# A change to a kernel

A Trainium2 kernel in raw Bass. Each change is traced through the code before it is run; then its result is given, and at the end why.

## The inputs

From the reference program:

~~~python
kernel_name = 'mk_flamingo_gated_d1_seqx_r4_e28f19'
~~~

The reference program's inputs, by name, type and shape:

~~~text
x: float32 [4, 512, 512]
itok_BxS_13_99985: int32 [4, 512]
ctx_2048: float32 [4, 512, 512]
g_xattn: float32 [1]
g_ffn: float32 [1]
L0_ffn_gate_w: float32 [512, 1536]
L0_ffn_up_w: float32 [512, 1536]
L0_ffn_down_w: float32 [1536, 512]
L0_ffn_gate_scale: float32 [1536]
L0_ffn_up_scale: float32 [1536]
L0_ffn_down_scale: float32 [512]
~~~

## The kernel

This version passes the check below. Parts that the changes do not touch are left out, as marked.

~~~python
from contextlib import ExitStack
import concourse.bass as bass
from concourse import mybir
F32, F16, BF16, I32 = mybir.dt.float32, mybir.dt.float16, mybir.dt.bfloat16, mybir.dt.int32
ALU = mybir.AluOpType
ACT = mybir.ActivationFunctionType
AX = mybir.AxisListType
RMAX = bass.bass_isa.ReduceOp.max
ds = bass.ds
P = 128
LN_EPS = 1e-5
VOCAB, EXPERTS = 25000, 4
PER_EXPERT = VOCAB // EXPERTS
X_SCALE = 2.0 ** 11
POW2_MASK = 0x7F800000
FP8_STEP = 2.0 ** 20
FP8_FLOOR = FP8_STEP * 2.0 ** -6 * (1 + 2.0 ** -19)
def build(nc, x, token_ids, ctx, g_xattn, g_ffn, gate_w, up_w, down_w, gate_scale, up_scale, down_scale, out):
    B, S, D = x.shape
    TOK = B * S
    TILES = TOK // P
    E = ctx.shape[0]
    KC = D // P
    INNER = gate_w.shape[1]
    IC = INNER // P
    STEPS = TILES + E - 1
    GROUPS = TOK // 512
    TPG = TILES // GROUPS
    SLABS = 3 * IC
    EARLY = 21
    EARLY_NORMS = 18
    LATE_ORDER = ("g2", "d3", "g3", "d4", "g4", "g5", "d5", "g6", "g7", "d6", "d7", "d8", "d9", "d10", "d11")
    TURNS = {25: 11, 27: 12, 29: 13, 31: 14, 33: 15}
    STATS1_LEAD = 4
    STATS2_LAG = 6
    NORM2_LAG = 7
    X2_LAG = 8
    ROUNDS = TILES + STATS1_LEAD + STATS2_LAG
    PER_WORD = 8
    WORDS = -(-STEPS // PER_WORD)
    assert E == EXPERTS and KC == 4 and D == 512 and IC == 3 * KC and STEPS == 19
    x_rows = x.rearrange("b s d -> (b s) d")
    out_rows = out.rearrange("b s d -> (b s) d")
    ids_v = token_ids.rearrange("b s -> (b s)").rearrange("(p c) -> p c", c=TILES)
    ctx_v = ctx.rearrange("e (r p) d -> e p r d", p=P)
    gate_v = gate_w.rearrange("(k p) n -> p k n", p=P)
    up_v = up_w.rearrange("(k p) n -> p k n", p=P)
    down_v = down_w.rearrange("(k p) n -> p k n", p=P)
    with ExitStack() as stack:
        def sb(name, shape, dt):
            return stack.enter_context(nc.sbuf_tensor(name, shape, dt))
        def sem(name):
            return stack.enter_context(nc.semaphore(name))
        xs = sb("xs", [P, TILES, D], F32)
        M = sb("M", [P, E, 2, KC, 512], F16)
        X2 = sb("X2", [P, TILES, 2, KC, P], F16)
        W8 = sb("W8", [P, 3 * IC, 512], BF16)
        cs = sb("cs", [P, 2, KC, D], F32)
        ws = sb("ws", [P, 4, 512], F32)
        w_big = sb("w_big", [P, 4, 512], F32)
        w_sum = sb("w_sum", [P, 512], F32)
        sq = sb("sq", [P, 2, 512], BF16)
        warm = sb("warm", [P, 1], F32)
        xn = sb("xn", [P, D], F32)
        x2n = sb("x2n", [P, 2, D], F32)
        x2rows = sb("x2rows", [P, 2, 2 * D], F16)
        hTh = sb("hTh", [P, 2, KC * P], F16)
        hTl = sb("hTl", [P, 2, KC * P], F16)
        silu_z = sb("silu_z", [P, 512], F32)
        h = sb("h", [P, 512], F32)
        sg = cs[:, 0, 0:2, :]
        fuse = cs[:, 0, 2:4, :]
        fh = cs[:, 1, 0:1, :].rearrange("p a n -> p (a n)").bitcast(F16).rearrange("p (b n) -> p b n", b=2)
        fl = cs[:, 1, 1:2, :].rearrange("p a n -> p (a n)").bitcast(F16).rearrange("p (b n) -> p b n", b=2)
        last_parts = w_sum[:].bitcast(F16).rearrange("p (b n) -> p b n", b=2)
        ident = sb("ident", [P, P], F32)
        zero = sb("zero", [P, P], F32)
        below = sb("below", [P, P], BF16)
        ones = sb("ones", [P, P], BF16)
        ones32 = sb("ones32", [P, P], F32)
        iota_q = sb("iota_q", [P, P], F16)
        tok_no = sb("tok_no", [P, TILES], F16)
        step128 = sb("step128", [P, STEPS], F32)
        step_pos = sb("step_pos", [P, STEPS], F32)
        ones64 = sb("ones64", [P, E * TILES], F32)
        ln_mul = sb("ln_mul", [P, 2, 2], F32)
        ln_half = sb("ln_half", [P, 1, 2], F32)
        mhalf = sb("mhalf", [P, IC], F32)
        ids = sb("ids", [P, TILES], I32)
        cge = sb("cge", [P, E + 1, TILES], F32)
        onehot = sb("onehot", [P, E * TILES], BF16)
        incl = sb("incl", [P, E * TILES], F32)
        base = sb("base", [P, E * TILES], F32)
        rank_e = sb("rank_e", [P, E * TILES], F32)
        rank_m = sb("rank_m", [P, E * TILES], F32)
        rank_f = sb("rank_f", [P, TILES], F32)
        rank_i = sb("rank_i", [P, TILES], I32)
        row_i = sb("row_i", [P, TILES], I32)
        tile_i = sb("tile_i", [P, TILES], I32)
        row_f = sb("row_f", [P, TILES], F32)
        tile_f = sb("tile_f", [P, TILES], F16)
        row_hot = sb("row_hot", [P, TILES, P], F16)
        tile_eq = sb("tile_eq", [P, TILES, TILES], F16)
        tile_tok = sb("tile_tok", [P, TILES, TILES], F16)
        order = sb("order", [P, TILES], I32)
        bound = sb("bound", [P, E - 1], F32)
        past = sb("past", [P, STEPS], F32)
        past2 = sb("past2", [P, STEPS], F32)
        e_of = sb("e_of", [P, STEPS + 1], F32)
        e_pairs = sb("e_pairs", [P, (STEPS + 1) // 2], F32)
        e_quads = sb("e_quads", [P, (STEPS + 1) // 4], F32)
        e_words = sb("e_words", [P, WORDS], F32)
        walk = sb("walk", [P, WORDS], I32)
        y_step = sb("y_step", [P, STEPS], F32)
        z_step = sb("z_step", [P, STEPS], F32)
        h_step = sb("h_step", [P, STEPS], F32)
        y_sums = sb("y_sums", [P, 2, STEPS], F32)
        y_all = sb("y_all", [P, STEPS], F32)
        step_hot = sb("step_hot", [P, E, STEPS], F32)
        step_sel = sb("step_sel", [P, 3, E, STEPS], F32)
        begun = sb("begun", [P, STEPS], F32)
        pos = sb("pos", [P, STEPS], F32)
        past_start = sb("past_start", [P, E - 1, STEPS], F32)
        cnt2 = sb("cnt2", [P, STEPS], F32)
        cnt3 = sb("cnt3", [P, STEPS], F32)
        mask = sb("mask", [P, STEPS], F32)
        gx = sb("gx", [P, 1], F32)
        gf = sb("gf", [P, 1], F32)
        tgx = sb("tgx", [P, 1], F32)
        tgf = sb("tgf", [P, 1], F32)
        tgx24 = sb("tgx24", [P, 1], F32)
        gs_rows = sb("gs_rows", [IC, P], F32)
        us_rows = sb("us_rows", [IC, P], F32)
        gs = sb("gs", [P, IC], F32)
        us = sb("us", [P, IC], F32)
        dsc = sb("dsc", [P, D], F32)
        dsb = sb("dsb", [P, D], F32)
        part_ssq = sb("part_ssq", [P, E + 1], F32)
        m_sum = sb("m_sum", [P, E], F32)
        half_exp = sb("half_exp", [P, E], I32)
        m_exp = sb("m_exp", [P, E], I32)
        m_scale = sb("m_scale", [P, E], F32)
        m_inv = sb("m_inv", [P, E], F32)
        m_inv2 = sb("m_inv2", [P, E], F32)
        z_scale = sb("z_scale", [P, E], F32)
        h_scale = sb("h_scale", [P, E], F32)
        y_scale = sb("y_scale", [P, E], F32)
        stats = sb("stats", [P, 4, 2, 6], F32)
        mv = sb("mv", [P, 4, 2, 2], F32)
        prep = sb("prep", [P, 4, 2, 2], F32)
        ln_tab = sb("ln_tab", [P, ROUNDS, 2, 2], F32)
        col_ssq = sb("col_ssq", [P, 2, IC], F32)
        late_norms = sb("late_norms", [P, 2 * KC * KC], F32)
        gu = sb("gu", [P, IC], F32)
        gu2 = sb("gu2", [P, IC], F32)
        nn = sb("nn", [P, IC], F32)
        b2 = sb("b2", [P, IC], F32)
        b2c = sb("b2c", [P, IC], F32)
        b_inv = sb("b_inv", [P, IC], F32)
        f_top = sb("f_top", [P, IC], F32)
        f_scale = sb("f_scale", [P, IC], F32)
        f_inv = sb("f_inv", [P, IC], F32)
        gate_mul = sb("gate_mul", [P, IC], F32)
        up_mul0 = sb("up_mul0", [P, IC], F32)
        up_mul = sb("up_mul", [P, IC], F32)
        bank = [stack.enter_context(nc.psum_tensor(f"bank{i}", [P, 512], F32)) for i in range(8)]
        Z = [bank[0], bank[5]]
        XT = [bank[2], bank[4]]
        HT, Y, M0_SUM, SMALL = bank[1], bank[3], bank[4], bank[6]
        MT_FIRST = [bank[5], bank[7], bank[0], bank[1]]
        ACC = [bank[0], bank[1], bank[2], bank[3]]
        GATE = [bank[5], bank[7]]
        UP = [bank[6], bank[4]]
        M_SUM = 192
        HOT = bank[7][:, 0:E * STEPS].rearrange("p (e s) -> p e s", e=E)
        consts = sem("consts")
        ids_in = sem("ids_in")
        params_in = sem("params_in")
        dsc_in = sem("dsc_in")
        ctx_in = [sem(f"ctx_in{e}") for e in range(E)]
        w_in = [sem(f"w_in{i}") for i in range(4)]
        sort_v = sem("sort_v")
        onehot_done = sem("onehot_done")
        counts_done = sem("counts_done")
        rank_read = sem("rank_read")
        place_done = sem("place_done")
        row_hot_done = sem("row_hot_done")
        last_hot_done = sem("last_hot_done")
        tile_eq_done = sem("tile_eq_done")
        tile_tok_done = sem("tile_tok_done")
        order_mm = sem("order_mm")
        order_done = sem("order_done")
        gathered = [sem(f"gathered{i}") for i in range(8)]
        mask_done = sem("mask_done")
        walk_done = sem("walk_done")
        scales_done = sem("scales_done")
        tanh_done = sem("tanh_done")
        gates_done = sem("gates_done")
        dsb_done = sem("dsb_done")
        ssq_done = sem("ssq_done")
        msum_done = sem("msum_done")
        mchain = sem("mchain")
        mscale_done = sem("mscale_done")
        minv2_done = sem("minv2_done")
        mT_done = sem("mT_done")
        mhi_done = sem("mhi_done")
        stats_done = sem("stats_done")
        aggregated = sem("aggregated")
        mv_done = sem("mv_done")
        ln_chain = sem("ln_chain")
        ln_done = sem("ln_done")
        ys_done = sem("ys_done")
        step_hot_done = sem("step_hot_done")
        step_sel_done = sem("step_sel_done")
        e_of_done = sem("e_of_done")
        mask_chain = sem("mask_chain")
        y_sel_done = sem("y_sel_done")
        y_sums_done = sem("y_sums_done")
        y_all_done = sem("y_all_done")
        mlow_pool = sem("mlow_pool")
        m_scaled = sem("m_scaled")
        zh_tables_done = sem("zh_tables_done")
        y_table_done = sem("y_table_done")
        m_split = sem("m_split")
        mlow_done = sem("mlow_done")
        m_in = sem("m_in")
        m_ready = sem("m_ready")
        xn_done = sem("xn_done")
        xT_done = sem("xT_done")
        xhi_done = sem("xhi_done")
        xlo_done = sem("xlo_done")
        z_done = sem("z_done")
        silu_done = sem("silu_done")
        h_done = sem("h_done")
        hT_done = sem("hT_done")
        hhi_done = sem("hhi_done")
        hlo_done = sem("hlo_done")
        y_done = sem("y_done")
        x1_done = sem("x1_done")
        x2n_done = sem("x2n_done")
        x2T_in = [sem("x2T_in0"), sem("x2T_in1")]
        x2lo_done = sem("x2lo_done")
        abs_done = sem("abs_done")
        big_done = sem("big_done")
        sum_done = sem("sum_done")
        q_done = sem("q_done")
        sq_done = sem("sq_done")
        scaled = sem("scaled")
        norm_read = sem("norm_read")
        norm_done = sem("norm_done")
        fchain = sem("fchain")
        norms_read = sem("norms_read")
        b2_done = sem("b2_done")
        pool_f = sem("pool_f")
        binv_done = sem("binv_done")
        fscale_done = sem("fscale_done")
        gate_done = sem("gate_done")
        up_done = sem("up_done")
        sg_done = sem("sg_done")
        fuse_done = sem("fuse_done")
        fh_done = sem("fh_done")
        fl_done = sem("fl_done")
        down_done = sem("down_done")
        acc_done = sem("acc_done")
        acc_free = sem("acc_free")
        half_gate = sem("half_gate")
        half_up = sem("half_up")
        half_sg = sem("half_sg")
        half_fuse = sem("half_fuse")
        half_fh = sem("half_fh")
        half_fl = sem("half_fl")
        added = sem("added")
        added_last = sem("added_last")
        stored = sem("stored")
        N_CONSTS = 17
        def expert_rows(e):
            if e < 2:
                return cs[:, e]
            return X2[:, KC * e:KC * e + KC].rearrange("p t a k i -> p t (a k i)").bitcast(F32)
        def expert_split(e):
            first = 12 + 2 * KC * (e - 1)
            return W8[:, first:first + 2 * KC, :].rearrange("p n i -> p (n i)").bitcast(F16).rearrange(
                "p (r a i) -> p r a i", r=KC, a=2)
        def slab_tile(g, t):
            v = X2[:, g * TPG + t] if isinstance(g, int) else X2[:, ds(g * TPG + t, 1)]
            pat = "p a k i -> p (a k i)" if isinstance(g, int) else "p t a k i -> p (t a k i)"
            return v.rearrange(pat).bitcast(F32)
        def x2_part(tile, part):
            return X2[:, tile, part]
        def x2_row(tile, part):
            return x2rows[:, tile % 2, part * D:(part + 1) * D]
        def x2_landed(engine, tile):
            for slot in range(2):
                engine.wait_ge(x2T_in[slot], 16 * ((tile - slot) // 2 + 1))
        def x_tile(tile, part, k):
            if isinstance(tile, int):
                return X2[:, tile, part, k, :]
            return X2[:, ds(tile, 1), part, k, :].rearrange("p t i -> p (t i)")
        def x2_group(g, part, k):
            if isinstance(g, int):
                return X2[:, g * TPG:(g + 1) * TPG, part, k, :]
            return X2[:, ds(g * TPG, TPG), part, k, :]
        def slab_slot(n):
            return n % 4
        def slab_turn(n):
            return sum(slab_slot(m) == slab_slot(n) for m in range(n + 1))
        def slab_before(n):
            return max((m for m in range(n) if slab_slot(m) == slab_slot(n)), default=None)
        def gu_slab(a, k):
            n = 2 * KC * a + k
            return n if n < EARLY_NORMS else EARLY + LATE_ORDER.index(f"g{k}")
        def down_slab(c):
            return EARLY_NORMS + c if EARLY_NORMS + c < EARLY else EARLY + LATE_ORDER.index(f"d{c}")
        def walk_words(engine):
            engine.wait_ge(walk_done, 1)
            return [None] * WORDS
        def load_word(engine, words, i):
            words[i] = engine.value_load(walk[0:1, i:i + 1], min_val=0, max_val=4 ** PER_WORD - 1)
        def expert_of(words, s):
            return (words[s // PER_WORD] >> (2 * (s % PER_WORD))) & 3
        def quantised(lo):
            return 0 if lo < 2 or lo >= STEPS - 1 else 2 if lo in (7, 9, 12, 14, 16) else 1
        def first_slab(lo):
            return sum(quantised(i) for i in range(lo))
        def slot_of(n, lo, i):
            return slab_slot(n) if isinstance(n, int) else (first_slab(lo) + i) % 2
        def slabs_of(s, lo):
            return [s - lo + first_slab(lo) + i for i in range(quantised(lo))]
        def squared_of(s, lo):
            return [s - lo + first_slab(lo - 2) + i for i in range(quantised(lo - 2))] if lo < STEPS - 1 else []
        def is_last_unit(g, c):
            return isinstance(g, int) and g == GROUPS - 1 and c == IC - 1
        def half_tokens(i):
            return slice(i * 2 * P, (i + 1) * 2 * P)
        def fuse_part(g, c, part):
            return last_parts[:, part, :] if is_last_unit(g, c) else (fh, fl)[part][:, c % 2, :]
        def xs_tile(tile):
            if isinstance(tile, int):
                return xs[:, tile, :]
            return xs[:, ds(tile, 1), :].rearrange("p a d -> p (a d)")
        def ln_col(r, which, i):
            if isinstance(r, int):
                return ln_tab[:, r, which, i:i + 1]
            return ln_tab[:, ds(r, 1), which, i:i + 1].rearrange("p a i -> p (a i)")
        block = stack.enter_context(nc.Block())
        @block.sync
        def _(sp):
# ... lines 348 to 368 left out
            def turn_expert(e):
# ... lines 370 to 376 left out
                sp.wait_ge(m_in, 16 * KC * e)
                sp.nop().then_inc(m_ready, 1)
            def turn_x2(tile):
                sp.wait_ge(x2lo_done, tile + 1)
                sp.dma_start_transpose(X2[:, tile].rearrange("p a k i -> p (a k) i"),
                                       x2rows[:, tile % 2, :]).then_inc(x2T_in[tile % 2], 16)
# ... lines 383 to 398 left out
        def _(pool):
# ... lines 400 to 424 left out
            def last_hot(c):
                return g.tensor_scalar(row_hot[:, c, :], iota_q[:], row_f[:, c:c + 1], None, ALU.is_equal)
# ... lines 427 to 434 left out
            def gather(t, done):
                g.indirect_dma_start(out=xs[:, t, :], out_offset=None, in_=x_rows[:],
                                     in_offset=bass.IndirectOffsetOnAxis(ap=order[:, t:t + 1], axis=0)
                                     ).then_inc(done, 16)
            def ln_scalars(r, slot, lo, hi):
                rr = slice(r, r + 1) if isinstance(r, int) else ds(r, 1)
                pool.wait_ge(mv_done, r + 1)
                g.tensor_tensor(ln_tab[:, rr, lo:hi, 0], prep[:, slot:slot + 1, lo:hi, 1], ln_half[:, :, lo:hi],
                                ALU.pow).then_inc(ln_chain, 1)
                pool.wait_ge(ln_chain, r + 1)
                g.tensor_tensor(ln_tab[:, rr, lo:hi, 1], prep[:, slot:slot + 1, lo:hi, 0], ln_tab[:, rr, lo:hi, 0],
                                ALU.mult).then_inc(ln_done, 1)
            starts = [base[:, e * TILES:e * TILES + 1] for e in range(1, E)]
            def mask_places():
                pool.wait_ge(e_of_done, 1)
                g.tensor_scalar(begun[:], e_of[:, 0:STEPS], -float(P), None, ALU.mult).then_inc(mask_chain, 1)
                pool.wait_ge(mask_chain, 1)
                g.tensor_tensor(pos[:], begun[:], step_pos[:], ALU.add).then_inc(mask_chain, 1)
            def mask_starts():
                pool.wait_ge(mask_chain, 2)
                for i in range(E - 1):
                    ins = g.tensor_scalar(past_start[:, i], pos[:], starts[i], None, ALU.is_ge)
                ins.then_inc(mask_chain, 1)
            def mask_last():
                pool.wait_ge(mask_chain, 3)
                g.tensor_tensor(cnt2[:], past_start[:, 0], past_start[:, 1], ALU.add).then_inc(mask_chain, 1)
                pool.wait_ge(mask_chain, 4)
                g.tensor_tensor(cnt3[:], cnt2[:], past_start[:, 2], ALU.add).then_inc(mask_chain, 1)
                pool.wait_ge(mask_chain, 5)
                g.tensor_tensor(begun[:], cnt3[:], e_of[:, 0:STEPS], ALU.subtract).then_inc(mask_chain, 1)
                pool.wait_ge(mask_chain, 6)
                g.tensor_scalar(mask[:], begun[:], 0.0, None, ALU.is_equal).then_inc(mask_done, 1)
# ... lines 467 to 490 left out
            def expert_low(e):
                pool.wait_ge(m_scaled, e - 1)
                for r in range(KC):
                    g.tensor_tensor(expert_split(e)[:, r, 1, :], expert_rows(e)[:, r, :], expert_split(e)[:, r, 0, :],
                                    ALU.subtract).then_inc(mlow_pool, 1)
# ... lines 496 to 511 left out
            def round_slab(n, slot):
                pool.wait_ge(big_done, n + 1)
                if not (isinstance(n, int) and n == 0):
                    pool.wait_ge(q_done, n)
                g.tensor_tensor(w_sum[:], ws[:, slot], w_big[:, slot], ALU.add).then_inc(sum_done, 1)
                pool.wait_ge(sum_done, n + 1)
                dst = W8[:, n, :] if isinstance(n, int) else W8[:, ds(n, 1), :].rearrange("p a n -> p (a n)")
                g.tensor_tensor(dst, w_sum[:], w_big[:, slot], ALU.subtract).then_inc(q_done, 1)
            def ffn_norm(i, lo, hi):
                pool.wait_ge(b2_done, i + 1)
                g.tensor_tensor(b_inv[:, lo:hi], b2c[:, lo:hi], mhalf[:, lo:hi], ALU.pow).then_inc(pool_f, 1)
                pool.wait_ge(pool_f, i + 1)
                g.tensor_scalar(f_top[:, lo:hi], b_inv[:, lo:hi], 2.0 ** 15 / 512, None,
                                ALU.mult).then_inc(binv_done, 1)
            def x2_low(tile):
                pool.wait_ge(x2n_done, tile + 1)
                g.tensor_tensor(x2_row(tile, 1), x2n[:, tile % 2, :], x2_row(tile, 0),
                                ALU.subtract).then_inc(x2lo_done, 1)
            def step(s, lo):
# ... lines 531 to 543 left out
                for i, n in enumerate(slabs):
                    if n == 12:
                        pool.wait_ge(m_ready, E)
                    round_slab(n, slot_of(n, lo, i))
                if 2 <= lo < 5:
# ... lines 549 to 572 left out
        def _(act):
# ... lines 574 to 583 left out
            def first_high():
                act.wait_ge(mscale_done, 1)
                for k in range(KC):
                    act.wait_ge(mT_done, k + 1)
                    a.activation(M[:, 0, 0, k, :], MT_FIRST[k][:], ACT.Identity,
                                 scale=m_scale[:, 0:1]).then_inc(mhi_done, 1)
            def expert_rows_high(e):
                act.wait_ge(mscale_done, 2 if e < E - 1 else 3)
                a.activation(expert_split(e)[:, :, 0, :], expert_rows(e), ACT.Copy,
                             scale=m_scale[:, e:e + 1]).then_inc(m_split, 1)
            def expert_rows_scaled(e):
                act.wait_ge(m_split, e)
                a.activation(expert_rows(e), expert_rows(e), ACT.Copy,
                             scale=m_scale[:, e:e + 1]).then_inc(m_scaled, 1)
            def normalise(tile):
                act.wait_ge(ln_done, tile + 1)
                if tile:
                    act.wait_ge(xT_done, tile)
                a.activation(xn[:], xs[:, tile, :], ACT.Identity, scale=ln_tab[:, tile, 0, 0:1],
                             bias=ln_tab[:, tile, 0, 1:2]).then_inc(xn_done, 1)
            def x_high(tile):
                act.wait_ge(xT_done, tile + 1)
                a.activation(x2_part(tile, 0), XT[tile % 2][:].rearrange("p (k i) -> p k i", k=KC),
                             ACT.Copy).then_inc(xhi_done, 1)
# ... lines 608 to 616 left out
            def slab_abs(n, slot, count, before):
                act.wait_ge(w_in[slot], 16 * count)
                if before is not None:
                    act.wait_ge(q_done, before + 1)
                a.activation(w_big[:, slot], ws[:, slot], ACT.Abs, scale=FP8_STEP).then_inc(abs_done, 1)
            def slab_square(n, slot, count):
                act.wait_ge(q_done, n + 1)
                if not (isinstance(count, int) and count < 2):
                    act.wait_ge(norm_done, count - 1)
                w = W8[:, n, :] if isinstance(n, int) else W8[:, ds(n, 1), :].rearrange("p a n -> p (a n)")
                a.activation(sq[:, slot, :], w, ACT.Square).then_inc(sq_done, 1)
            def scale_down(c):
                act.wait_ge(fscale_done, 1 + c // (2 * KC))
                act.wait_ge(q_done, down_slab(c) + 1)
                w = W8[:, down_slab(c), :]
                a.activation(w, w, ACT.Copy, scale=f_inv[:, c:c + 1]).then_inc(scaled, 1)
# ... lines 633 to 653 left out
            def h_high(s, lo):
                act.wait_ge(hT_done, s + 1)
                if lo >= 2:
                    act.wait_ge(y_done, s - 1)
                a.activation(hTh[:, lo % 2, :], HT[:], ACT.Copy).then_inc(hhi_done, 1)
# ... lines 659 to 693 left out
            def gate_silu(g, c):
                act.wait_ge(gate_done, g * IC + c + 1)
                if isinstance(g, int) and g == 0 and c == 0:
                    act.wait_ge(gates_done, 2)
                if not (isinstance(g, int) and g * IC + c < 2):
                    act.wait_ge(fuse_done, g * IC + c - 1)
                a.activation(sg[:, c % 2, :], GATE[c % 2][:], ACT.Silu,
                             scale=gate_mul[:, c:c + 1]).then_inc(sg_done, 1)
            def fuse_high(g, c):
                act.wait_ge(fuse_done, g * IC + c + 1)
                if not (isinstance(g, int) and g * IC + c < 2 or is_last_unit(g, c)):
                    act.wait_ge(down_done, g * IC + c - 1)
                a.activation(fuse_part(g, c, 0), fuse[:, c % 2, :], ACT.Copy).then_inc(fh_done, 1)
            def half_silu(i):
                c = IC - 1
                act.wait_ge(half_gate, i + 1)
                if i == 0:
                    act.wait_ge(fuse_done, (GROUPS - 1) * IC + c - 1)
                a.activation(sg[:, c % 2, half_tokens(i)], GATE[(c + i) % 2][:, half_tokens(i)], ACT.Silu,
                             scale=gate_mul[:, c:c + 1]).then_inc(half_sg, 1)
            def half_high(i):
                c = IC - 1
                act.wait_ge(half_fuse, i + 1)
                a.activation(last_parts[:, 0, half_tokens(i)], fuse[:, c % 2, half_tokens(i)],
                             ACT.Copy).then_inc(half_fh, 1)
            def late_abs(c):
                for n in range(EARLY + 2 * c, min(EARLY + 2 * c + 2, SLABS)):
                    slab_abs(n, slab_slot(n), slab_turn(n), slab_before(n))
            def late_second(c):
                if 4 <= c < 7:
                    for i in range(2):
                        n = gu_slab(2, 2 + 2 * (c - 4) + i)
                        slab_square(n, i, EARLY_NORMS + 2 * (c - 4) + i)
                if c >= 3:
                    scale_down(c)
            def late_norm(c):
                act.wait_ge(norm_done, EARLY_NORMS + 2 * (c - 4))
                a.activation(late_norms[:, 2 * KC * (c - 4):2 * KC * (c - 3)], GATE[(c + 1) % 2][:, 0:2 * KC],
                             ACT.Copy).then_inc(norm_read, 1)
# ... lines 733 to 742 left out
            def group(g, first, last):
                for c in range(2, IC - 1 if last else IC):
                    gate_silu(g, c)
                    if first and 5 <= c < 8:
                        late_norm(c)
                    if first:
# ... lines 749 to 767 left out
        def _(dve):
            v = nc.vector
            chained = [0]
            def link(ins, s_, count):
                count[0] += 1
                ins.then_inc(s_, 1)
                dve.wait_ge(s_, count[0])
# ... lines 775 to 802 left out
            def prepare(slot, lo, hi):
                v.scalar_tensor_tensor(out=prep[:, slot, lo:hi, 0], in0=mv[:, slot, lo:hi, 0], scalar=-1.0,
                                       in1=ln_mul[:, lo:hi, 0], op0=ALU.mult, op1=ALU.mult)
                v.scalar_tensor_tensor(out=prep[:, slot, lo:hi, 1], in0=mv[:, slot, lo:hi, 1], scalar=LN_EPS,
                                       in1=ln_mul[:, lo:hi, 1], op0=ALU.add, op1=ALU.mult).then_inc(mv_done, 1)
# ... lines 808 to 836 left out
            def copy_order():
                dve.wait_ge(order_mm, 1)
                v.tensor_copy(order[:], SMALL[:, 128:128 + TILES]).then_inc(order_done, 1)
            copy_order()
            expert_scales(0, 1)
            def first_low(chunks):
                for k in chunks:
                    dve.wait_ge(mhi_done, k + 1)
                    ins = v.scalar_tensor_tensor(out=M[:, 0, 1, k, :], in0=MT_FIRST[k][:], scalar=m_scale[:, 0:1],
                                                 in1=M[:, 0, 0, k, :], op0=ALU.mult, op1=ALU.subtract)
                    if k == KC - 1:
                        ins.then_inc(m_ready, 1)
            dve.wait_ge(mscale_done, 1)
            def step_no(ins):
                ins.then_inc(sort_v, 1)
                chained[0] += 1
# ... lines 853 to 887 left out
            def slab_big(n, slot):
                dve.wait_ge(abs_done, n + 1)
                v.tensor_scalar(w_big[:, slot], w_big[:, slot], FP8_FLOOR, None, ALU.max).then_inc(big_done, 1)
            def tile_stats(slot, which, tile):
                return v.bn_stats(stats[:, slot, which, :], xs_tile(tile))
            def aggregate(r, slot, lo, hi):
                dve.wait_ge(stats_done, r + 1)
                if not (isinstance(r, int) and r < STATS1_LEAD):
                    dve.wait_ge(ln_done, r - 1)
                dve.nop(nofuse=True)
# ... lines 898 to 903 left out
            def h_low(s, lo):
                dve.wait_ge(hhi_done, s + 1)
                v.tensor_tensor(hTl[:, lo % 2, :], HT[:], hTh[:, lo % 2, :], ALU.subtract).then_inc(hlo_done, 1)
            def x1_low(tile):
                dve.wait_ge(xhi_done, tile + 1)
                v.tensor_tensor(x2_part(tile, 1), XT[tile % 2][:].rearrange("p (k i) -> p k i", k=KC), x2_part(tile, 0),
                                ALU.subtract).then_inc(xlo_done, 1)
# ... lines 911 to 927 left out
            def add_expert(s):
                dve.wait_ge(y_table_done, 1 if s < E - 1 else 2)
                dve.wait_ge(y_done, s + 1)
                dve.wait_ge(xn_done, min(s + 2, TILES))
                row = xs_tile((s - expert_of(words, s)) & (TILES - 1) if s else 0)
                v.scalar_tensor_tensor(out=row, in0=Y[:], scalar=y_step[:, s:s + 1], in1=row,
                                       op0=ALU.mult, op1=ALU.add).then_inc(x1_done, 1)
            fcount = [0]
            def norm_sums(norms, a0, a1):
                for a in range(a0, a1):
                    src = norms[:, (a - a0) * 2 * KC * KC:(a - a0 + 1) * 2 * KC * KC]
                    ins = v.tensor_reduce(col_ssq[:, :, a * KC:(a + 1) * KC],
                                          src.rearrange("p (w k j) -> p w j k", w=2, k=KC), AX.X, ALU.add)
                ins.then_inc(norms_read, 1)
            def norms_in():
                dve.wait_ge(scales_done, 1)
                dve.wait_ge(norm_done, EARLY_NORMS)
                v.tensor_copy(late_norms[:, 0:2 * KC], SMALL[:, 4 * KC * KC:4 * KC * KC + 2 * KC])
                norm_sums(SMALL, 0, 2)
            def ffn_norms(a0, a1):
                dve.wait_ge(norms_read, 1 + a0 // 2)
                c = slice(a0 * KC, a1 * KC)
                v.tensor_tensor(nn[:, c], col_ssq[:, 0, c], col_ssq[:, 1, c], ALU.mult)
                link(v.tensor_tensor(gu[:, c], gs[:, c], us[:, c], ALU.mult), fchain, fcount)
                link(v.tensor_tensor(gu2[:, c], gu[:, c], gu[:, c], ALU.mult), fchain, fcount)
                link(v.tensor_tensor(b2[:, c], nn[:, c], gu2[:, c], ALU.mult), fchain, fcount)
                v.tensor_scalar(b2c[:, c], b2[:, c], 1e-30, 1e38, ALU.max, ALU.min).then_inc(b2_done, 1)
            def ffn_scales(i, a0, a1):
                c = slice(a0 * KC, a1 * KC)
                dve.wait_ge(binv_done, i + 1)
                link(v.tensor_scalar(f_scale[:, c].bitcast(I32), f_top[:, c].bitcast(I32), POW2_MASK, None,
                                     ALU.bitwise_and), fchain, fcount)
                dve.wait_ge(gates_done, 2)
                v.tensor_tensor(up_mul[:, c], up_mul0[:, c], f_scale[:, c], ALU.mult)
                v.reciprocal(f_inv[:, c], f_scale[:, c]).then_inc(fscale_done, 1)
            def round_stats(s, lo):
                if lo < 8 and lo % 2 == 0:
                    dve.wait_ge(gathered[3 + lo // 2], 32)
                if lo == 8:
# ... lines 967 to 976 left out
            def expert_low(e):
                dve.wait_ge(m_split, e)
                for r in range(0, KC, 2):
                    v.scalar_tensor_tensor(out=expert_split(e)[:, r:r + 2, 1, :], in0=expert_rows(e)[:, r:r + 2, :],
                                           scalar=m_scale[:, e:e + 1], in1=expert_split(e)[:, r:r + 2, 0, :],
                                           op0=ALU.mult, op1=ALU.subtract).then_inc(mlow_done, 2)
# ... lines 983 to 992 left out
            def hot_steps():
                v.tensor_tensor(step_hot[:], e_of[:, 0:STEPS].unsqueeze(1).to_broadcast([P, E, STEPS]),
                                iota_q[:, 0:E].unsqueeze(2).to_broadcast([P, E, STEPS]),
                                ALU.is_equal).then_inc(step_hot_done, 1)
                v.tensor_tensor(HOT, e_of[:, 0:STEPS].unsqueeze(1).to_broadcast([P, E, STEPS]),
                                iota_q[:, 0:E].unsqueeze(2).to_broadcast([P, E, STEPS]),
                                ALU.is_equal).then_inc(step_hot_done, 1)
# ... lines 1000 to 1003 left out
            def step(s, lo):
# ... lines 1005 to 1032 left out
                if 5 <= lo < TILES - 1:
                    x1_low(s + 1)
                if lo >= 2 and lo != 3:
                    h_low(s - 1, lo - 1)
                if lo == STEPS - 1:
# ... lines 1038 to 1049 left out
                    add_expert(2)
                if lo >= 4:
                    round_stats(s, lo)
                for n in slabs_of(s, lo):
                    slab_big(n, slab_slot(n))
                if 5 <= lo < STEPS - 1:
                    add_expert(s - 2)
                if lo == 6:
                    dve.wait_ge(scales_done, 1)
                    v.tensor_scalar(gate_mul[:], gs[:], 1.0 / X_SCALE, None, ALU.mult)
                    v.tensor_scalar(up_mul0[:], us[:], 1.0 / X_SCALE, None, ALU.mult).then_inc(gates_done, 1)
            for s in range(STEPS):
                step(s, s)
            def late_stats(i):
                dve.wait_ge(x1_done, STEPS - 2 + i)
                tile_stats((STEPS + i) % 2, 1, TILES - 3 + i).then_inc(stats_done, 1)
                aggregate(STEPS + STATS1_LEAD + i, (STEPS + i) % 2, 1, 2)
            def late_sum(n):
                if n < SLABS:
                    slot = slab_slot(n)
                    dve.wait_ge(abs_done, n + 1)
                    dve.wait_ge(q_done, n)
                    v.scalar_tensor_tensor(out=w_sum[:], in0=w_big[:, slot], scalar=FP8_FLOOR, in1=ws[:, slot],
                                           op0=ALU.max, op1=ALU.add).then_inc(sum_done, 1)
            def late_round(n):
                if n < SLABS:
                    dve.wait_ge(sum_done, n + 1)
                    v.scalar_tensor_tensor(out=W8[:, n, :], in0=w_big[:, slab_slot(n)], scalar=FP8_FLOOR, in1=w_sum[:],
                                           op0=ALU.max, op1=ALU.subtract, reverse1=True).then_inc(q_done, 1)
            def unit_fuse(g, c):
                u = g * IC + c
                dve.wait_ge(up_done, u + 1)
                dve.wait_ge(sg_done, u + 1)
                if isinstance(g, int) and g == 0 and c % (2 * KC) == 0:
                    dve.wait_ge(fscale_done, 1 + c // (2 * KC))
                if not (isinstance(g, int) and g * IC + c < 2):
                    dve.wait_ge(fl_done, u - 1)
                v.scalar_tensor_tensor(out=fuse[:, c % 2, :], in0=UP[c % 2][:], scalar=up_mul[:, c:c + 1],
                                       in1=sg[:, c % 2, :], op0=ALU.mult, op1=ALU.mult).then_inc(fuse_done, 1)
            def half_unit_fuse(i):
                c = IC - 1
                dve.wait_ge(half_up, i + 1)
                dve.wait_ge(half_sg, i + 1)
                if i == 0:
                    dve.wait_ge(fl_done, (GROUPS - 1) * IC + c - 1)
                v.scalar_tensor_tensor(out=fuse[:, c % 2, half_tokens(i)], in0=UP[(c + i) % 2][:, half_tokens(i)],
                                       scalar=up_mul[:, c:c + 1], in1=sg[:, c % 2, half_tokens(i)], op0=ALU.mult,
                                       op1=ALU.mult).then_inc(half_fuse, 1)
            def half_unit_low(i):
                c = IC - 1
                dve.wait_ge(half_fh, i + 1)
                v.tensor_tensor(last_parts[:, 1, half_tokens(i)], fuse[:, c % 2, half_tokens(i)],
                                last_parts[:, 0, half_tokens(i)], ALU.subtract).then_inc(half_fl, 1)
            def unit_low(g, c):
                u = g * IC + c
                if not (isinstance(g, int) and g * IC + c < 2 or is_last_unit(g, c)):
                    dve.wait_ge(down_done, u - 1)
                dve.wait_ge(fh_done, u + 1)
                v.tensor_tensor(fuse_part(g, c, 1), fuse[:, c % 2, :], fuse_part(g, c, 0),
                                ALU.subtract).then_inc(fl_done, 1)
            h_low(STEPS - 1, STEPS - 1)
            ffn_scales(0, 0, 2)
            late_sum(EARLY)
            add_expert(STEPS - 2)
            late_round(EARLY)
            late_sum(EARLY + 1)
            late_round(EARLY + 1)
            late_stats(0)
            unit_fuse(0, 0)
            add_expert(STEPS - 1)
            unit_low(0, 0)
            late_stats(1)
            unit_fuse(0, 1)
            unit_low(0, 1)
            def group(g, first, last):
                for c in range(2, IC - 1 if last else IC):
                    unit_fuse(g, c)
                    if first:
                        late_sum(EARLY + 2 * c - 2)
                    unit_low(g, c)
                    if first:
                        late_round(EARLY + 2 * c - 2)
                        late_sum(EARLY + 2 * c - 1)
                        late_round(EARLY + 2 * c - 1)
                        if c == 2:
                            late_stats(2)
                    if first and c == 7:
                        dve.wait_ge(norm_read, 3)
                        norm_sums(late_norms, 2, 3)
                        ffn_norms(2, 3)
                        ffn_scales(1, 2, 3)
                    if first and c == IC - 2:
                        dve.wait_ge(dsc_in, 16)
                        dve.wait_ge(tanh_done, 2)
                        v.tensor_scalar(dsb[:], dsc[:], tgf[:, 0:1], None, ALU.mult).then_inc(dsb_done, 1)
                if last:
                    for i in range(2):
                        half_unit_fuse(i)
                        half_unit_low(i)
                else:
                    unit_fuse(g + 1, 0)
                    unit_low(g + 1, 0)
                for t in range(TPG):
                    if t < TPG - 1 or last:
                        dve.wait_ge(acc_done, g * (TPG - 1) + t + 1)
                    else:
                        dve.wait_ge(down_done, g * IC + IC)
                    if first and t == 0:
                        dve.wait_ge(dsb_done, 1)
                    v.tensor_tensor(slab_tile(g, t), ACC[t][:], dsb[:], ALU.mult).then_inc(acc_free, 1)
                    if last:
                        dve.wait_ge(acc_free, g * TPG + t + 1)
                        v.tensor_tensor(xs[:, g * TPG + t, :], xs[:, g * TPG + t, :], slab_tile(g, t),
                                        ALU.add).then_inc(added_last, 1)
                if not last:
                    unit_fuse(g + 1, 1)
                    unit_low(g + 1, 1)
            group(0, True, False)
            with dve.Fori(1, GROUPS - 1) as gi:
                group(gi, False, False)
            group(GROUPS - 1, False, True)
        @block.tensor
        def _(pe):
            t_ = nc.tensor
            def transpose4(dst, src, done):
                for k in range(KC):
                    ins = t_.matmul(dst[:, k * P:(k + 1) * P], src[:, k * P:(k + 1) * P], ident[:],
                                    is_transpose=True, start=(k == 0), stop=(k == KC - 1))
                ins.then_inc(done, 1)
            pe.wait_ge(consts, N_CONSTS)
            pe.wait_ge(onehot_done, 1)
            t_.matmul(SMALL[:, 0:64], below[:], onehot[:], start=True, stop=True)
            t_.matmul(SMALL[:, 64:128], ones[:], onehot[:], start=True, stop=True).then_inc(counts_done, 1)
            def first_turn(chunks):
                pe.wait_ge(ctx_in[0], 16)
                for k in chunks:
                    for r in range(KC):
                        ins = t_.matmul(MT_FIRST[k][:, r * P:(r + 1) * P], expert_rows(0)[:, r, k * P:(k + 1) * P],
                                        ident[:], is_transpose=True, start=(r == 0), stop=(r == KC - 1))
                    ins.then_inc(mT_done, 1)
            first_turn(range(KC // 2))
            pe.wait_ge(tile_tok_done, 1)
            pe.wait_ge(rank_read, 1)
            for c in range(TILES):
                if c % (TILES // 2) == 0:
                    pe.wait_ge(row_hot_done, c // (TILES // 2) + 1)
                if c == TILES - 3:
                    pe.wait_ge(last_hot_done, 1)
                ins = t_.matmul(SMALL[:, 128:128 + TILES], row_hot[:, c, :], tile_tok[:, c, :],
                                start=(c == 0), stop=(c == TILES - 1))
            ins.then_inc(order_mm, 1)
            pe.wait_ge(ssq_done, 1)
            t_.matmul(M0_SUM[:, 0:1], ones32[:], part_ssq[:, 0:1], start=True, stop=True).then_inc(msum_done, 1)
            first_turn(range(KC // 2, KC))
            for i in range(16):
                t_.matmul(XT[0][:], row_hot[:, 0, :], row_hot[:, 0:KC, :].rearrange("p c i -> p (c i)"),
                          start=True, stop=True)
            pe.wait_ge(order_done, 1)
            words = walk_words(pe)
            load_word(t_, words, 0)
            pe.wait_ge(xn_done, 1)
            transpose4(XT[0], xn, xT_done)
            def expert_block(e, part, k):
                if isinstance(e, int):
                    return M[:, e, part, k, :]
                return M[:, ds(e, 1), part, k, :].rearrange("p a f -> p (a f)")
            def z_operands(s, lo):
                e = expert_of(words, s) if lo else 0
                tile = (s - e) & (TILES - 1)
                return e + 1, [(x_tile(tile, lhs, k), expert_block(e, rhs, k))
                        for lhs, rights in ((0, (0, 1)), (1, (0,))) for k in range(KC) for rhs in rights]
            def turn_x(tile):
                if tile >= 2:
                    pe.wait_ge(xlo_done, tile - 1)
                pe.wait_ge(xn_done, tile + 1)
                transpose4(XT[tile % 2], xn, xT_done)
            def product_z(s, lo, matrices, operands):
                pe.wait_ge(m_ready, matrices)
                pe.wait_ge(xhi_done, min(s + 1, TILES))
                if lo >= 2:
                    pe.wait_ge(h_done, s - 1)
                for n, (lhs, rhs) in enumerate(operands):
                    if n == 2 * KC:
                        pe.wait_ge(xlo_done, min(s + 1, TILES))
                    if lo == 0 and n == 2 * KC:
                        turn_x(1)
                        pe.wait_ge(ssq_done, 4)
                        t_.matmul(SMALL[:, M_SUM + 1:M_SUM + E - 1], ones32[:], part_ssq[:, 1:E - 1], start=True,
                                  stop=False)
                        t_.matmul(SMALL[:, M_SUM + E - 2:M_SUM + E - 1], ones32[:], part_ssq[:, E:E + 1], start=False,
                                  stop=True).then_inc(msum_done, 1)
                    ins = t_.matmul(Z[lo % 2][:], lhs, rhs, start=(n == 0), stop=(n == 3 * KC - 1))
                ins.then_inc(z_done, 1)
            def turn_h(s, lo):
                pe.wait_ge(h_done, s + 1)
                if lo >= 1:
                    pe.wait_ge(hlo_done, s)
                transpose4(HT, h, hT_done)
            def product_y(s, lo):
                e = expert_of(words, s) if lo else 0
                pe.wait_ge(hhi_done, s + 1)
                if lo >= 1:
                    pe.wait_ge(x1_done, s)
                for k in range(KC):
                    for part in range(2):
                        t_.matmul(Y[:], hTh[:, lo % 2, k * P:(k + 1) * P], expert_block(e, part, k),
                                  start=(k == 0 and part == 0), stop=False)
                pe.wait_ge(hlo_done, s + 1)
                for k in range(KC):
                    ins = t_.matmul(Y[:], hTl[:, lo % 2, k * P:(k + 1) * P], expert_block(e, 0, k), start=False,
                                    stop=(k == KC - 1))
                ins.then_inc(y_done, 1)
            def step(s, lo):
                if 1 <= lo < E:
                    turn_x(s + 1)
                product_z(s, lo, *z_next[0])
                if E <= lo < TILES - 1:
                    turn_x(s + 1)
                if lo == 2:
                    pe.wait_ge(params_in, 64)
                    pe.wait_ge(mscale_done, 2)
                    t_.matmul(SMALL[:, 160:160 + IC], gs_rows[:], ident[0:IC, 0:IC], is_transpose=True, start=True,
                              stop=True)
                    t_.matmul(SMALL[:, 176:176 + IC], us_rows[:], ident[0:IC, 0:IC], is_transpose=True, start=True,
                              stop=True)
                if lo == 2:
                    pe.wait_ge(ssq_done, E + 1)
                    t_.matmul(SMALL[:, M_SUM + E - 1:M_SUM + E], ones32[:], part_ssq[:, E - 1:E], start=True,
                              stop=True).then_inc(msum_done, 1)
                if lo in (2, 3):
                    product_y(s - 2, lo - 2)
                if lo >= 1:
                    turn_h(s - 1, lo - 1)
                for n in squared_of(s - 1, lo - 1) if lo >= 1 else ():
                    norms(n, n, n % 2, SMALL, KC * n)
                if lo in (3, 4):
                    load_word(t_, words, lo - 2)
                if lo < STEPS - 1:
                    z_next[0] = z_operands(s + 1, lo + 1)
                if lo >= 4:
                    product_y(s - 2, lo - 2)
            def norms(n, count, slot, dst, col):
                pe.wait_ge(sq_done, count + 1)
                if isinstance(n, int) and n == 0:
                    pe.wait_ge(scales_done, 1)
                for j in range(KC):
                    out_col = dst[:, col + j:col + j + 1] if isinstance(col, int) else dst[:, ds(col + j, 1)]
                    ins = t_.matmul(out_col, sq[:, slot, j * P:(j + 1) * P], ones[:, 0:1], start=True, stop=True)
                ins.then_inc(norm_done, 1)
            z_next = [z_operands(0, 0)]
            for s in range(STEPS):
                step(s, s)
            def late_norms_of(c):
                pe.wait_ge(sg_done, c)
                for i in range(2):
                    norms(gu_slab(2, 2 + 2 * (c - 5) + i), EARLY_NORMS + 2 * (c - 5) + i, i, GATE[(c + 1) % 2], i * KC)
            def gate_or_up(g, c, which):
                a, j = c // KC, c % KC
                dst, first, free, done = ((GATE, 0, sg_done, gate_done), (UP, KC, fuse_done, up_done))[which]
                if not (isinstance(g, int) and g * IC + c < 2):
                    pe.wait_ge(free, g * IC + c - 1)
                for k in range(KC):
                    w = W8[:, gu_slab(a, first + k), j * P:(j + 1) * P]
                    for part in range(2):
                        ins = t_.matmul(dst[c % 2][:].rearrange("p (t i) -> p t i", t=TPG), w, x2_group(g, part, k),
                                        start=(k == 0 and part == 0), stop=(k == KC - 1 and part == 1))
                ins.then_inc(done, 1)
            def gate_up(g, c):
                if isinstance(g, int) and g == 0 and 6 <= c < 9:
                    pe.wait_ge(norm_read, c - 5)
                gate_or_up(g, c, 0)
                gate_or_up(g, c, 1)
            def down_tile(g, c, t):
                for part in range(2):
                    ins = t_.matmul(ACC[t][:], fuse_part(g, c, part)[:, t * P:(t + 1) * P], W8[:, down_slab(c), :],
                                    start=(c == 0 and part == 0), stop=(c == IC - 1 and part == 1))
                return ins
            def down(g, c):
                pe.wait_ge(fl_done, g * IC + c + 1)
                if isinstance(g, int) and g == 0:
                    pe.wait_ge(scaled, c + 1)
                for t in range(TPG):
                    if c == 0:
                        if isinstance(g, int) and g == 0:
                            pe.wait_ge(x1_done, STEPS)
                        else:
                            pe.wait_ge(acc_free, (g - 1) * TPG + t + 1)
                    ins = down_tile(g, c, t)
                    if c == IC - 1 and t < TPG - 1:
                        ins.then_inc(acc_done, 1)
                ins.then_inc(down_done, 1)
            turn_h(STEPS - 1, STEPS - 1)
            x2_landed(pe, TPG - 1)
            gate_or_up(0, 0, 0)
            product_y(STEPS - 2, STEPS - 2)
            pe.wait_ge(norms_read, 1)
            gate_or_up(0, 0, 1)
            product_y(STEPS - 1, STEPS - 1)
            gate_up(0, 1)
            gate_up(0, 2)
            down(0, 0)
            down(0, 1)
            def group(g, first):
                for c in range(3 if first else 2, IC):
                    gate_up(g, c)
                    if first and 5 <= c < 8:
                        late_norms_of(c)
                    down(g, c - 1)
                if first:
                    x2_landed(pe, TILES - 1)
                gate_up(g + 1, 0)
                down(g, IC - 1)
                gate_up(g + 1, 1)
                down(g + 1, 0)
            group(0, True)
            with pe.Fori(1, GROUPS - 1) as gi:
                group(gi, False)
            g = GROUPS - 1
            for c in range(2, IC - 2):
                gate_up(g, c)
                down(g, c - 1)
            gate_up(g, IC - 2)
            def half_product(i, dst, first, done):
                a, j, c = (IC - 1) // KC, (IC - 1) % KC, IC - 1
                for k in range(KC):
                    w = W8[:, gu_slab(a, first + k), j * P:(j + 1) * P]
                    for part in range(2):
                        ins = t_.matmul(dst[(c + i) % 2][:, half_tokens(i)].rearrange("p (t i) -> p t i", t=2), w,
                                        x2_group(g, part, k)[:, 2 * i:2 * i + 2, :],
                                        start=(k == 0 and part == 0), stop=(k == KC - 1 and part == 1))
                ins.then_inc(done, 1)
            for i in range(2):
                pe.wait_ge(sg_done, g * IC + IC - 2 + i)
                half_product(i, GATE, 0, half_gate)
                pe.wait_ge(fuse_done, g * IC + IC - 2 + i)
                half_product(i, UP, KC, half_up)
            pe.wait_ge(fl_done, g * IC + IC - 1)
            for t in range(TPG):
                for c in range(IC - 3, IC):
                    if c == IC - 1:
                        pe.wait_ge(half_fl, t // 2 + 1)
                    ins = down_tile(g, c, t)
                ins.then_inc(acc_done, 1)
_INS = ["x", "itok_BxS_13_99985", "ctx_2048", "g_xattn", "g_ffn", "L0_ffn_gate_w", "L0_ffn_up_w", "L0_ffn_down_w",
        "L0_ffn_gate_scale", "L0_ffn_up_scale", "L0_ffn_down_scale"]
def kernel(**inputs):
    import numpy as np
    import concourse.bacc as bacc
    from concourse.bass_utils import run_bass_kernel_spmd as run
    nc = bacc.Bacc("TRN2", target_bir_lowering=False, num_devices=1)
    arrays, args = {}, []
    for name in _INS:
        a = np.ascontiguousarray(inputs[name])
        arrays["in_" + name] = a
        args.append(nc.dram_tensor("in_" + name, a.shape, mybir.dt.from_np(a.dtype), kind="ExternalInput").ap())
    args.append(nc.dram_tensor("out_0", inputs["x"].shape, mybir.dt.float32, kind="ExternalOutput").ap())
# ... lines 1406 to 1409 left out
~~~

## The check

Each version is built for the chip and then run in the instruction-level simulator with its race detector on. The run must end, and the outputs must be finite and agree with the reference within bounds. A version can fail by a data race, a semaphore race, a deadlock, NaN or inf, wrong values, a read of memory that it has not written, or a refusal by the build. The simulator fills memory that was never written with NaN and refuses most reads of bytes that still belong to an earlier tile.

## Change 1, to the kernel above

~~~diff
--- before.py
+++ after.py
@@ -1217,18 +1217,24 @@
                 e = expert_of(words, s) if lo else 0
                 tile = (s - e) & (TILES - 1)
                 return e + 1, [(x_tile(tile, lhs, k), expert_block(e, rhs, k))
-                        for lhs, rights in ((0, (0, 1)), (1, (0,))) for k in range(KC) for rhs in rights]
+                        for lhs, rights in (((0, (0, 1)), (1, (0,))) if lo else ((0, (0,)), (0, (1,)), (1, (0,))))
+                        for k in range(KC) for rhs in rights]
             def turn_x(tile):
                 if tile >= 2:
                     pe.wait_ge(xlo_done, tile - 1)
                 pe.wait_ge(xn_done, tile + 1)
                 transpose4(XT[tile % 2], xn, xT_done)
             def product_z(s, lo, matrices, operands):
-                pe.wait_ge(m_ready, matrices)
+                if lo:
+                    pe.wait_ge(m_ready, matrices)
+                else:
+                    pe.wait_ge(mhi_done, KC)
                 pe.wait_ge(xhi_done, min(s + 1, TILES))
                 if lo >= 2:
                     pe.wait_ge(h_done, s - 1)
                 for n, (lhs, rhs) in enumerate(operands):
+                    if lo == 0 and n == KC:
+                        pe.wait_ge(m_ready, 1)
                     if n == 2 * KC:
                         pe.wait_ge(xlo_done, min(s + 1, TILES))
                     if lo == 0 and n == 2 * KC:
~~~

### Trace

1. The hunks, in order.
   - `z_operands` at `lo` 0 now lists three runs of four: x high × M high, x high × M low, x low × M high. It touches X2 tile 0 and `M[:, 0]`.
   - The entry wait of `product_z` at `lo` 0 changes from `m_ready` >= 1 to `mhi_done` >= 4.
   - A new wait for `m_ready` >= 1 stands at n == 4, inside the accumulation group in `Z[0]`, which is `bank[0]`.

2. Does the operand list still fit the indices? At `lo` 0 it holds 4 + 4 + 4 = 12 entries. `start` falls on n 0 and `stop` on n 11 = 3 * KC - 1. Entries 0 to 7 use x part 0, and 8 to 11 use part 1, so the `xlo_done` wait at n == 8 still precedes the first low read. The products are the same twelve, with only the fp32 sum order changed. At s = 1, 9 and 18 the other branch gives the old order and the old wait. Values close.

3. Who writes `M[:, 0, 0, k, :]` before n 0 to 3? ACT's `first_high` does, with four increments of `mhi_done`. The value 4 needs all of them, so the high half has landed. Is 4 reachable? Each needs `mT_done` k + 1 and `mscale_done`. PE issues both `first_turn` calls and the `part_ssq` sum before `product_z`, so no cycle arises there.

4. Who writes `M[:, 0, 1, k, :]` before n 4 to 7? DVE's `first_low` does, and it increments `m_ready` at k == 3. The new wait at n == 4 covers those reads. Later experts raise `m_ready` from SP after `m_in`; that shared semaphore was awaited at 1 before as well. This wait keeps its meaning and only moves.

5. What else did the old entry wait protect? `MT_FIRST = [bank[5], bank[7], bank[0], bank[1]]` and `Z = [bank[0], bank[5]]`. Chunk 2 of the transposed expert therefore lies in `bank[0]`, which is also the destination of the first Z product. It has two readers: ACT at k = 2, covered by `mhi_done`, and DVE at k = 2 through `in0=MT_FIRST[k][:]`. The DVE read starts only after `mhi_done` >= 3, and only the k = 3 instruction signals completion, through `m_ready`.

6. Run it: ACT finishes k = 0 to 3 and `mhi_done` is 4. PE then needs `xhi_done` >= 1. With that it issues the n 0 matmul into `bank[0]` with `start=True`, over all 128 partitions and 512 columns. DVE may still be before or inside k = 2. Its `mhi_done` >= 3 wait is already satisfied, and nothing in it refers to the PE write. The `m_ready` wait at n == 4 comes after four writes of the bank.

7. Could `xhi_done` close this indirectly? Its chain is `x_high(0)`, `xT_done`, `xn_done`, `ln_chain` 1, `mv_done` 1, and DVE's `prepare`. If the k = 2 call of `first_low` stood before the round 0 `prepare`, the chain might carry the order. The calls of `first_low(chunks)` and the first stats calls lie in left-out lines, so their order is not guessed at. PE's earlier `order_done` wait follows `copy_order()`, which precedes the `first_low` definition and cannot order it. No printed line places the k = 2 read before `xhi_done`.

8. What would the overlap mean? The Trainium skill's PSUM page says a TensorE write and a VectorE read of one bank and quadrant at once raise a collision. It asks for a semaphore guard by bank × quadrant. Beyond a collision, an early write would replace chunk 2 before its low part is formed.

9. The remaining banks: `bank[5]` is written by `product_z` at s = 1, which is issued after the n == 4 wait of s = 0, so DVE's chunk 0 read is complete. `bank[1]` as HT is first written by `turn_h(0, 0)` in step 1, again after `m_ready`. `turn_x(1)` writes `bank[4]` at n == 8, behind `m_ready` as before. `M0_SUM` in that bank is read for `expert_scales`, whose body is partly left out, but `mhi_done` follows `mscale_done`. These close.

10. Forecast: arithmetic and operand readiness hold, and no deadlock appears. The exposed access is the n 0 write of `bank[0]` against DVE's k = 2 read of `MT_FIRST[2]`. Its direct guard was the entry wait on `m_ready`, and the replacement that step 7 examined depends on unprinted DVE order. A data race on that bank is the likeliest first failure.

Verdict before the run: it fails with a data race (chance of passing: 27 in 100).

### Result

The version failed with a data race.

~~~text
PsumBankConflict: PSUM bank conflict (core 0): PE WRITE(bank0) and the earlier DVE READ(bank0) both use PSUM bank 0, partitions 0-31, and nothing orders them: the earlier instruction is DVE instruction #55 and engine PE is only synchronized with DVE instructions through #54.
Prior Instruction I-1519 : DVE TensorScalarPtr wait:S[mhi_done]>=3 out=[dt.float16@M_set+3072:[[16384, 128], [1, 512]]] in=[dt.float32@bank0_set:[[512, 128], [1, 512]], dt.float32@m_scale_set:[[4, 128], [1, 1]], dt.float16@M_set+1024:[[16384, 128], [1, 512]]] op0=AluOpType.mult reverse0=False op1=AluOpType.subtract reverse1=False apply_transpose=False is_tensor_scalar_addr=False is_scalar_tensor_tensor=True is_tensor_tensor_scan=False negate_second_output=False 
Current Instruction I-2991 :  PE Matmult wait:S[xhi_done]>=1 out=[dt.float32@bank0_set:[[512, 128], [1, 512]]] in=[dt.float16@M_set:[[16384, 128], [1, 512]], dt.float16@X2_set:[[16384, 128], [1, 128]]] start_tensor_calc=True stop_tensor_calc=False tile_size=(128, 128) tile_position=(0, 0) 
~~~

## Trying a fix

Steps 5 and 6 found it: PE's I-2991, waiting only for `xhi_done` >= 1, writes bank 0, while I-1519, DVE #55 behind `mhi_done` >= 3, reads `MT_FIRST[2]` there. PE is ordered only through #54. Moving chunk 2 to `bank[3]` keeps the early start.

~~~diff
--- before.py
+++ after.py
@@ -168,5 +168,5 @@
         XT = [bank[2], bank[4]]
         HT, Y, M0_SUM, SMALL = bank[1], bank[3], bank[4], bank[6]
-        MT_FIRST = [bank[5], bank[7], bank[0], bank[1]]
+        MT_FIRST = [bank[5], bank[7], bank[3], bank[1]]
         ACC = [bank[0], bank[1], bank[2], bank[3]]
         GATE = [bank[5], bank[7]]
~~~

The first four Z products then write a bank that no chunk occupies. `bank[3]` is `Y`, whose first printed write is `product_y(0, 0)` in step 2, after the `m_ready` wait that covers both readers of chunk 2. No count changes, and no storage is added. The remaining risk is an early use of bank 3 in a left-out line, or an order that the old entry wait gave unseen; both look unlikely. Chance of passing: 90 in 100.

The patched version passed the check.

The run confirms that moving chunk 2 of expert 0 to `bank[3]` removes the race; the patched version was not run on a chip. The patch cures the fault and gives up nothing of the change: the early start stays. The wait for `xhi_done` >= 1 is the one that I-2991 itself carries; PE has also awaited `mhi_done` >= 4 before it, which counts ACT's instructions and not DVE's. The forecast guessed that left-out lines do not use bank 3 early.

## Why change 1 failed

Two engines on one bank and quadrant need an order between them; the rule comes from the message and the Trainium skill's PSUM page.

Before the change, PE's entry wait on `m_ready` >= 1 gave that order, because DVE signals only at `k == KC - 1`, after its chunk 2 read. By that page a chip would be harmed when the two overlap: a collision error and wrong read data. If the write comes first, DVE reads Z products in place of chunk 2. No chip run is shown.

The trace in hindsight. Steps 5 and 6 decided it: they name the chunk 2 reader, its wait and the n 0 write of `bank[0]`, the exact pair in the message. Step 7 rested on left-out lines, the placing of the `first_low` calls and the first statistics. The result settles its doubt: the order that PE holds stops one DVE instruction short of the chunk 2 read. Step 9 closed `bank[5]` and `bank[1]` through the wait at n == 4. In the patched version the same wait also covers chunk 2 in `bank[3]`, which `product_y(0, 0)` overwrites in step 2. Step 9 also calls the body of `expert_scales` partly left out; none of that body is printed.

To carry over. When a wait at the head of a PSUM accumulation group is weakened or moved inward, check which earlier accesses of the destination bank by other engines the group's writes also waited for through it, including accesses on an engine that the replacement semaphore does not count.
